# A change to a kernel

A Trainium2 kernel in raw Bass. Each change is traced through the code before it is run; then its result is given, and at the end why.

## The inputs

From the reference program:

~~~python
kernel_name = 'mk_gnn_preln_d4_gnn_r16_a83d61'
~~~

The reference program's inputs, by name, type and shape:

~~~text
x: float32 [3125, 128]
src: int32 [50000]
dst: int32 [50000]
edge_weight: float32 [50000]
L0_gnn_W0: float32 [128, 64]
L0_gnn_b0: float32 [64]
L0_gnn_W1: float32 [128, 64]
L0_gnn_b1: float32 [64]
L0_gnn_fc0: float32 [64, 1]
L0_gnn_bf0: float32 [1]
L0_gnn_fc1: float32 [64, 1]
L0_gnn_bf1: float32 [1]
L1_gnn_W_lin: float32 [128, 128]
L1_gnn_b_lin: float32 [128]
L1_gnn_W_att: float32 [256, 4]
L1_gnn_b_att: float32 [4]
L2_gnn_Wq1: float32 [128, 512]
L2_gnn_bq1: float32 [512]
L2_gnn_Wk1: float32 [128, 512]
L2_gnn_bk1: float32 [512]
L2_gnn_Wv1: float32 [128, 512]
L2_gnn_bv1: float32 [512]
L2_gnn_Ws1: float32 [128, 512]
L2_gnn_bs1: float32 [512]
L2_gnn_Wq2: float32 [512, 256]
L2_gnn_bq2: float32 [256]
L2_gnn_Wk2: float32 [512, 256]
L2_gnn_bk2: float32 [256]
L2_gnn_Wv2: float32 [512, 256]
L2_gnn_bv2: float32 [256]
L2_gnn_Ws2: float32 [512, 128]
L2_gnn_bs2: float32 [128]
L3_gnn_ln_gamma: float32 [128]
L3_gnn_ln_beta: float32 [128]
L3_gnn_W: float32 [128, 256]
L3_gnn_b: float32 [128]
~~~

## The kernel

This version passes the check below. Parts that the changes do not touch are left out, as marked.

~~~python
import concourse.bass as bass
from concourse import mybir
from contextlib import ExitStack
class Steps:
    def __init__(self, eng, sem, i, per, first=0):
        self.eng, self.sem, self.start, self.per, self.n = eng, sem, i * per + first, per, 0
    def did(self, ins):
        self.n += 1
        ins.then_inc(self.sem, 1)
    def link(self, ins):
        self.did(ins)
        self.eng.wait_ge(self.sem, self.start + self.n)
    def end(self):
        assert self.n == self.per, (self.n, self.per)
def gnn_stack(nc, a, out):
    f32, bf16, i32 = mybir.dt.float32, mybir.dt.bfloat16, mybir.dt.int32
    ALU, ACT, AX = mybir.AluOpType, mybir.ActivationFunctionType, mybir.AxisListType.X
    ds = bass.ds
    x_in, src_in, dst_in, w_in = a["x"], a["src"], a["dst"], a["edge_weight"]
    P, F = 128, 128
    N, E = x_in.shape[0], src_in.shape[0]
    NB = -(-N // P)
    NFULL = N // P
    NREST = N - NFULL * P
    NP = NB * P
# ... lines 26 to 37 left out
    CB = 5
    CH = NB // CB
    CN = CB * P
    BIG = float(2.0 ** 120)
    NG = J // HU
# ... lines 43 to 46 left out
    with ctx:
        def sb(name, shape, dt=f32):
            return ctx.enter_context(nc.sbuf_tensor(name, shape, dt))
# ... lines 50 to 74 left out
        ident = sb("ident", [P, P])
# ... lines 76 to 80 left out
        def view(base, at, shape, dt=f32):
# ... lines 82 to 93 left out
        def carve(at, shape, dt=f32):
            return view(work, at, shape, dt)
        accf = acc[:, :, :].rearrange("p a b -> p (a b)")
# ... lines 97 to 105 left out
        zero_b = carve(9664, [512], bf16)
# ... lines 107 to 109 left out
        ohTq = carve(4480, [2, HU * P], bf16)
        ohw = carve(4480, [4, 512])
# ... lines 112 to 117 stand in the diff
        ohhi1 = carve(5120, [2, HU * 26])
        pick1 = carve(5568, [HU * 104])
# ... lines 120 to 125 left out
        earlier = carve(7296, [2, HU * P], bf16)
# ... lines 127 to 188 left out
        hs = carve(0, [CB, F])
        xc = carve(640, [CB, F])
        sq = carve(1280, [CB, F])
        hT = carve(1920, [CN])
        vs = carve(2560, [CB, F])
        h_all, hn_all, msg_all = (accf[:, n * NP:(n + 1) * NP].rearrange("p (b f) -> p b f", f=F) for n in range(3))
        bst = view(accf, 3 * NP, [NB, 6])
        mean_var = view(accf, 3 * NP + 160, [NB, 2])
        dev, inv, shift = (accf[:, 3 * NP + 224 + 32 * n:3 * NP + 224 + 32 * n + NB] for n in range(3))
        st = sb("st", [P, 64])
        ps = ctx.enter_context(nc.psum_tensor("ps", [P, 8, 512], f32))
        psf = ps[:, :, :].rearrange("p a b -> p (a b)")
        psum_blocks = psf[:, 0:NP].rearrange("p (b f) -> p b f", f=P)
        node1 = sb("node1", [P, NB, 16])
# ... lines 203 to 206 left out
        rest = view(accf, 12000, [NB, 4])
        pE = sb("pE", [P, 2, HU, 4])
        zE = sb("zE", [P, 2, HU, 4])
        aS = sb("aS", [P, 2 * HU, 4])
        xl = bigf[:, 0:NP].rearrange("p (b f) -> p b f", f=F)
# ... lines 212 to 219 stand in the diff
        bl2 = rec_s_words[:, 0:896]
        flags = rec_s_words[:, 896:896 + 12 * NB].rearrange("p (b f) -> p b f", f=12)
        bv_part = carve(6528, [512], bf16)
        wlin = h2T[:, 384:512]
# ... lines 224 to 229 stand in the diff
        ws1 = sb("ws1", [P, 512])
        qk_rows = sb("qk_rows", [P, 4, 129])
        bq1T = sb("bq1T", [P, 4])
# ... lines 233 to 236 left out
        w3 = h2T[:, 1440:1696]
        wqT = carve(4608, [4, P])
        wkT = view(h2T, 1696, [4, 129])
        qk_w = wq1
        wq2 = [view(wq1, 0, [2, 256]), view(bigf, 3 * NP + CB * 512, [2, 256])]
# ... lines 242 to 245 left out
        rows3 = sb("rows3", [P, 4, 128])
# ... lines 247 to 272 left out
        s_wT = sem("weights_transposed")
        s_wTe = sem("weights_transposed_copied")
        NWT = 38
# ... lines 276 to 284 stand in the diff
            return t[ds(i * CN, CN), :].rearrange("(b p) f -> p b f", p=P)
        made = {}
        def ph(name):
            if name not in made:
                made[name] = sem(name)
            return made[name]
        rounds = {n: r for r, n in enumerate(("L0h1", "L0h2", "L1C", "L2A", "L2D", "L2F", "L3"))}
        rel_rounds = {n: r for r, n in enumerate(("L1", "L1C", "L2A", "L2D"))}
        EARLIER = {"L0h2": 1, "L3": 2, "L2D": 1}
        SHARED = {"L0h1": "sum", "L0h2": "sum", "L3": "sum", "L2A": "dot", "L2D": "dot"}
        RING = {"L0h2": 0, "L1C": 1, "L2A": 2, "L2C": 3, "L2D": 4, "L2F": 5}
        CLOSED = {"L0h1": 1, "L0h2": 2, "L1C": 3, "L2F": 4, "L3": 5}
# ... lines 297 to 305 stand in the diff
        FILLED = {"n2": 0, "n2b": CH, "late": 2 * CH, "n3": 2 * CH + G}
        ROWS = {"n0": 0, "n2": 16 * CH, "n2b": 32 * CH, "n3": 48 * CH}
        FREE = {"n2": 1, "n2b": 2, "n3": 3}
        ROOTD = float(F) ** -0.5
# ... lines 310 to 320 left out
        def sig(name, what):
            return ph(SHARED.get(name, name) + what)
        def credit(eng, name, what, n):
            if name not in EARLIER:
                eng.sem_inc(sig(name, what), n)
# ... lines 326 to 356 left out
        def _(sp):
            sp.wait_ge(s_pad, 1)
            for to, edges, loaded in ((kI, src_in, ph("sources_loaded")), (oI, dst_in, s_key), (wF, w_in, s_key)):
                sp.dma_start(to[:, 0:JM], edges[0:P * JM].rearrange("(p j) -> p j", j=JM)).then_inc(loaded, 16)
                sp.dma_start(to[0:EP, JM:JE], edges[P * JM:E].rearrange("(p j) -> p j", j=HU)).then_inc(loaded, 16)
# ... lines 362 to 366 left out
            def key_rows(o):
                sp.wait_ge(ph("keyT_written"), 16 * o + 16)
                with sp.Fori(0, NG // 2) as i:
                    for s in (0, 1):
                        sp.wait_ge(ph("key_rows_used"), o * NG + i * 2 + s + 1)
                        at = ds(i * 2 * HU + s * HU, HU)
                        sp.dma_start(loB[:, s, :], loT_dram[o][at, :].rearrange("t e -> (t e)").partition_broadcast(P)).then_inc(s_rowsB[s], 16)
# ... lines 374 to 404 left out
            with sp.Fori(0, CH) as i:
                sp.wait_ge(ph("n0_evac"), i + 2)
                sp.dma_start(table_rows(t_v0, i), vs).then_inc(ph("node_rows"), 16)
                sp.wait_ge(ph("node_rows"), ROWS["n0"] + i * 16 + 16)
# ... lines 409 to 532 left out
        def _(pool):
# ... lines 534 to 549 left out
            def scatter(o):
                def slots(i, h, free):
# ... lines 552 to 557 left out
                    at = slice(h * HU, (h + 1) * HU)
# ... lines 559 to 669 left out
        def _(dve):
            V = nc.vector
            flow = Steps(dve, ph("flow"), 0, 0)
# ... lines 673 to 742 left out
            def rows_of_edges(o):
# ... lines 744 to 754 left out
                def mask(i, s):
                    g = o * NG + i * 2 + s
                    dve.wait_ge(ph("compared"), g + 1)
                    V.tensor_tensor(earlier[:, s, :].rearrange("p (k e) -> p k e", e=P), psf[:, s * 1024:s * 1024 + HU * P].rearrange("p (k e) -> p k e", e=P),
                                    lower.unsqueeze(1).to_broadcast([P, HU, P]), ALU.mult).then_inc(ph("masked"), 1)
                def then(i, s):
# ... lines 761 to 775 left out
                    V.scalar_tensor_tensor(rowI[o][:, ds(i * 2 * HU + s * HU, HU)], low_, float(TP), high_, ALU.mult, ALU.add).then_inc(ph("rows_ready"), 1)
# ... lines 777 to 796 left out
            def layer_norm(s, xin, root_ready, to=hs):
                s.link(V.tensor_reduce(st[:, 0:CB], xin, AX, ALU.add))
                s.link(V.tensor_scalar(st[:, 8:8 + CB], st[:, 0:CB], 1.0 / F, None, ALU.mult))
                s.link(V.tensor_tensor(xc, xin, st[:, 8:8 + CB].unsqueeze(2).to_broadcast([P, CB, F]), ALU.subtract))
                s.link(V.tensor_tensor(sq, xc, xc, ALU.mult))
                s.link(V.tensor_reduce(st[:, 16:16 + CB], sq, AX, ALU.add))
                s.link(V.tensor_scalar(st[:, 24:24 + CB], st[:, 16:16 + CB], 1.0 / F, 1e-5, ALU.mult, ALU.add))
                root_ready()
                s.link(V.reciprocal(st[:, 40:40 + CB], st[:, 32:32 + CB]))
                s.link(V.tensor_tensor(to, xc, st[:, 40:40 + CB].unsqueeze(2).to_broadcast([P, CB, F]), ALU.mult))
# ... lines 807 to 809 left out
            def sweep_one_hots(name, o, weighted):
                def half(i, h):
                    dve.wait_ge(sig(name, "_product"), nth(name, i, h) + 1)
                    s = h % 2
                    at = slice(s * HU, (s + 1) * HU)
                    if weighted:
                        one_hots(ohm[:, at, :], o, i, h).then_inc(sig(name, "_plain"), 1)
                        dve.wait_ge(sig(name, "_plain"), nth(name, i, h) + 1)
                        w = rec[o][:, tiles_of(i, h), 2:3].to_broadcast([P, HU, P])
                        V.tensor_tensor(oh[:, at, :], ohm[:, at, :], w, ALU.mult).then_inc(sig(name, "_onehot"), 1)
                    else:
                        one_hots(oh[:, at, :], o, i, h).then_inc(sig(name, "_onehot"), 1)
# ... lines 822 to 833 left out
            dve.sem_inc(ph("node_turned"), 1)
            with dve.Fori(0, CH) as i:
                s = Steps(dve, ph("node_dve"), i, NLN, DONE["n0"])
                dve.wait_ge(ph("node_turned"), TURNED["n0"] + i + 1)
                layer_norm(s, x[:, ds(i * CB, CB), :], lambda: dve.wait_ge(ph("node_root"), ROOTS["n0"] + i + 1))
# ... lines 839 to 849 left out
            dve.wait_ge(ph("node_rows"), ROWS["n0"] + 16 * CH)
# ... lines 851 to 855 left out
            V.memset(zero_b, 0.0).then_inc(ph("sums_zero"), 1)
            sweep_one_hots("L0h1", 0, True)
            dve.wait_ge(ph("closed"), CLOSED["L0h1"])
# ... lines 859 to 861 left out
            def encode(hop, agg, dg):
# ... lines 863 to 868 left out
                link(V.reciprocal(r, t))
                link(V.tensor_tensor(r, r, m, ALU.mult))
                link(V.tensor_tensor(y, agg, bc(r, 64), ALU.mult))
                link(V.tensor_tensor(y, y, brow[:, 0:1, hop * 64:hop * 64 + 64].to_broadcast([P, NB, 64]), ALU.add))
                link(V.tensor_tensor(q, y, brow[:, 1:2, hop * 64:hop * 64 + 64].to_broadcast([P, NB, 64]), ALU.mult))
# ... lines 874 to 880 left out
            dve.wait_ge(s_w0, 128)
            encode(0, acc[:, :, 0:64], acc[:, :, 128])
# ... lines 883 to 888 stand in the diff
            bv_all, bv_now, bv_out = bv4[:, :, :].rearrange("p h f -> p (h f)"), bv_part[0:12, :], bv12[:, :, :].rearrange("p h f -> p (h f)")
            for n in range(3):
# ... lines 891 to 893 left out
                if n == 0:
                    link(V.tensor_scalar(bv_out, bv_now, third[:, 0:1], None, ALU.mult))
# ... lines 896 to 915 stand in the diff
                    lk_(V.tensor_copy(parts[n], value))
                    if n < 2:
                        lk_(V.tensor_tensor(value, value, parts[n], ALU.subtract))
            for table, values in ((node12, node1[:, :, 12:16]), (node11, node1[:, :, 0:4])):
# ... lines 920 to 925 left out
            def scores_first(i, h):
# ... lines 927 to 934 left out
                V.tensor_tensor(hi, bc(dhiF[:, tiles_of(i, h)], NB),
                                bval[:, 0:NB].unsqueeze(1).to_broadcast([P, HU, NB]), ALU.is_equal).then_inc(ph("L1_high"), 1)
# ... lines 937 to 1055 left out
            link(V.memset(zero_b, 0.0))
# ... lines 1057 to 1059 left out
            link(V.tensor_tensor(xl, xl, bc(tmN[:, :], F), ALU.mult))
            link(V.tensor_tensor(x[:, :, :], x[:, :, :], xl, ALU.add))
            ahead(dve, messages_first, messages)
            dve.wait_ge(ph("closed"), CLOSED["L1C"])
            link(V.tensor_tensor(x[:, :, :], x[:, :, :], psum_blocks, ALU.add))
# ... lines 1065 to 1085 stand in the diff
                    V.tensor_tensor(big[:, i * CB + b, :].rearrange("p (h f) -> p h f", f=F), ps[:, 2 + b, :].rearrange("p (h f) -> p h f", f=F),
                                    qk_rows[:, :, 0:F], ALU.add).then_inc(ph("n2_evac"), 1)
                V.tensor_tensor(node1[:, i * CB:(i + 1) * CB, 0:4], ps[:, 7, 0:CB * 4].rearrange("p (b f) -> p b f", f=4),
                                qk_rows[:, :, F].unsqueeze(1).to_broadcast([P, CB, 4]), ALU.add).then_inc(ph("n2_evac"), 1)
            statistics("n2")
# ... lines 1091 to 1093 left out
            link(V.tensor_copy(rest, node1[:, :, 0:4]))
# ... lines 1095 to 1143 left out
            def first_head(i, h, k):
# ... lines 1145 to 1149 left out
                V.tensor_tensor(ohw[:, k % 4:k % 4 + 2, 0:P], ohm[:, s * HU + k:s * HU + k + 2, :],
                                relw[:, s, k:k + 2, 1:2].to_broadcast([P, 2, P]), ALU.mult).then_inc(ph("L2C_onehot"), 1)
            def values_l2c(i, h, nxt):
# ... lines 1153 to 1155 left out
                def add(k):
                    dve.wait_ge(ph("L2C_product"), m * HU + k + 1 + 4)
                    part = acc[:, ds(blocks[k], 1), :]
                    V.tensor_tensor(part, part, ps[:, k % 4, :].unsqueeze(1), ALU.add).then_inc(ph("L2C_added"), 1)
# ... lines 1160 to 1242 left out
            dve.sem_inc(ph("scored"), 1)
            softmax(2, 1, 2, False)
# ... lines 1245 to 1251 stand in the diff
                m = half_no(i, h)
                dve.wait_ge(ph("L2F_product"), m + 1)
# ... lines 1254 to 1268 left out
            dve.wait_ge(ph("closed"), CLOSED["L2F"])
            link(V.tensor_tensor(x[:, :, :], x[:, :, :], psum_blocks, ALU.add))
            dve.sem_inc(ph("node_turned"), 1)
# ... lines 1272 to 1274 left out
            for i in range(CH):
                part = slice(i * CB, (i + 1) * CB)
                dve.wait_ge(ph("node_normed"), NORMED["n3b"] + (i + 1) * CB)
# ... lines 1278 to 1283 left out
            for i in range(CH):
                part = slice(i * CB, (i + 1) * CB)
                dve.wait_ge(ph("node_mm"), MM["n3"] + i + 1)
# ... lines 1287 to 1293 left out
            dve.wait_ge(ph("closed"), CLOSED["L3"])
            dve.sem_inc(ph("node_turned"), 1)
            for i in range(CH):
                part = slice(i * CB, (i + 1) * CB)
                V.tensor_tensor(acc[:, part, 0:F], psum_blocks[:, part, :], bc(sums[:, part, 3], F), ALU.mult).then_inc(ph("node_dve"), 1)
            for i in range(CH):
                part, at = slice(i * CB, (i + 1) * CB), 1024 + 2048 * (i % 2)
                dve.wait_ge(ph("node_mm"), MM["n4"] + i + 1)
                V.tensor_tensor(x[:, part, :], x[:, part, :], psf[:, at:at + CN].rearrange("p (b f) -> p b f", f=F),
                                ALU.add).then_inc(ph("node_dve"), 1)
        @block.scalar
        def _(act):
            A = nc.scalar
            act.sem_inc(ph("counts_kept"), 2)
            def keep_counts(o):
                act.wait_ge(ph("keyT_turned"), o + 1)
                A.activation(loTs[0:JQ, :, :].rearrange("p q e -> p (q e)"), ps[0:JQ, 7, :], ACT.Copy).then_inc(ph("keyT_copied"), 1)
                with act.Fori(0, NG // 2) as i:
                    for s in (0, 1):
                        act.wait_ge(ph("counted"), o * NG + i * 2 + s + 3)
                        A.activation(counts[:, :, ds(i * 2 * HU + s * HU, HU)],
                                     ps[:, 4 + s, 0:HU * NB].rearrange("p (k b) -> p b k", b=NB), ACT.Copy).then_inc(ph("counts_kept"), 1)
            def high_bases(o):
                act.wait_ge(ph("sort_steps"), SORTED["bases"] + o * 4)
                with act.Fori(0, NG // 2) as i:
                    for s in (0, 1):
                        act.wait_ge(ph("found"), o * NG + i * 2 + s + 1)
                        A.activation(base_hi[:, s, :].rearrange("p (k b) -> p k b", b=NB), bases_of(i, s),
                                     ACT.Copy).then_inc(ph("base_high"), 1)
            keep_counts(0)
            high_bases(0)
            act.sem_inc(ph("node_mm"), 1)
            act.sem_inc(ph("node_stored"), 1)
            with act.Fori(0, CH) as i:
                act.wait_ge(ph("node_dve"), DONE["n0"] + i * NLN + VAR)
                A.activation(st[:, 32:32 + CB], st[:, 24:24 + CB], ACT.Sqrt).then_inc(ph("node_root"), 1)
                act.wait_ge(ph("node_turned"), TURNED["n0"] + i + 2)
                act.wait_ge(ph("node_mm"), MM["n0"] + i + 1)
                A.activation(hT, psf[:, 0:CN], ACT.Copy).then_inc(ph("node_hT"), 1)
                act.wait_ge(ph("node_mm"), MM["n0"] + i + 2)
                act.wait_ge(ph("node_stored"), STORED["n0"] + i + 1)
                A.activation(vs.rearrange("p b f -> p (b f)"), psf[:, 1024:1024 + CN], ACT.Copy).then_inc(ph("n0_evac"), 1)
# ... lines 1336 to 1339 left out
            A.activation(relTs[0:TQ, :, :].rearrange("p q e -> p (q e)"), ps[0:TQ, 7, :], ACT.Copy).then_inc(s_rele, 1)
            act.wait_ge(s_relp, 2)
            A.activation(dloTs[0:TQ, :, :].rearrange("p q e -> p (q e)"), ps[0:TQ, 6, :], ACT.Copy).then_inc(s_rele, 1)
            act.wait_ge(s_w0, 128)
            for hop in (0, 1):
                act.wait_ge(ph("l0e_sum"), hop + 1)
                A.activation(l0_small[:, 4, 0:NB], l0_small[:, 3, 0:NB], ACT.Sigmoid,
                             bias=bf_b[:, hop:hop + 1]).then_inc(ph("l0e_gate"), 1)
            act.wait_ge(s_wt, NWT * 16)
            act.wait_ge(s_wT, 1)
# ... lines 1350 to 1355 stand in the diff
            A.activation(qk_w[:, 0:384].rearrange("p (h f) -> p h f", f=F), three[:, :, 0:F], ACT.Copy)
            A.activation(qk_w[:, 384:512], ps[:, 6, 0:F], ACT.Copy)
# ... lines 1358 to 1373 stand in the diff
                act.wait_ge(ph("sm_ends_turned"), n + 1)
                A.activation(rows[0:H, 0, 0:TQ], ps[0:H, 5, 0:TQ], ACT.Copy)
                A.activation(rows[0:H, 1, 0:TQ], ps[0:H, 5, P:P + TQ], ACT.Copy).then_inc(ph("sm_ends_copied"), 1)
# ... lines 1377 to 1379 left out
                if not show:
                    for h in range(H):
                        act.wait_ge(ph("sm_returned"), (0, 0, 4)[n] + h + 1)
                        A.activation(alpha[:, :, h].rearrange("p (r q) -> p q r", q=4),
                                     ps[:, h, 0:T].rearrange("p (q r) -> p q r", q=4), ACT.Copy, scale=factor).then_inc(ph("sm_back"), 1)
# ... lines 1385 to 1387 left out
            A.activation(relTs[0:TQ, :, :].rearrange("p q e -> p (q e)"), ps[0:TQ, 7, :], ACT.Copy).then_inc(s_rele, 1)
            def exp_l1c(i, h):
# ... lines 1390 to 1402 stand in the diff
                act.wait_ge(ph("node_turned"), TURNED["n2"] + i + 2)
                A.activation(h2T[:, i * CN:(i + 1) * CN], psf[:, 0:CN], ACT.Copy).then_inc(ph("node_hT"), 1)
            root("n2")
            norm("n2", 0, h_all, ACT.Relu, x)
            for i in range(CH):
                if i + 1 < CH:
                    norm("n2", i + 1, h_all, ACT.Relu, x)
# ... lines 1410 to 1423 left out
            def weigh_heads(i, h):
# ... lines 1425 to 1428 left out
                for k in range(HU):
                    act.wait_ge(ph("L2C_product"), m * HU + k + 1)
                    for hd in (0,) * (k >= HU - 2) + (1, 2) + (3,) * (k in BY_ACT):
                        ins = A.activation(ohw[:, k % 4, hd * P:(hd + 1) * P], ohm[:, s * HU + k, :], ACT.Copy,
                                           scale=relw[:, s, k, 1 + hd:2 + hd])
                    ins.then_inc(ph("L2C_scaled"), 1)
            each_half(act, weigh_heads)
            def keep_flags(i):
                act.wait_ge(ph("n2b_fl"), i + 1)
                A.activation(flT[0:12, i % 2, :], psf[0:12, 1024:1024 + CN], ACT.Copy).then_inc(ph("n2b_flT"), 1)
            act.wait_ge(ph("kept"), KEPT["L2C"])
            keep_flags(0)
            for i in range(CH):
                for h in range(4):
                    act.wait_ge(ph("n2b_o"), i * 4 + h + 1)
                    at = 2048 - 1024 * (h % 2)
                    A.activation(acc[:, i * CB:(i + 1) * CB, h * P:(h + 1) * P], psf[:, at:at + CN].rearrange("p (b f) -> p b f", f=P),
                                 ACT.Relu, bias=bs1T[:, h:h + 1]).then_inc(ph("n2b_h1"), 1)
# ... lines 1447 to 1449 left out
            def late_in(i, n):
                act.wait_ge(ph("late_evac"), i * 2 + n + 1)
                A.activation(late_h[:, n, :].unsqueeze(1), acc[:, ds(i * 2 + n, 1), :], ACT.Copy).then_inc(ph("late_in"), 1)
# ... lines 1453 to 1459 left out
            A.activation(sums[:, :, 0], deg[1][:, :], ACT.Sqrt).then_inc(ph("deg_root"), 1)
            def scale_l2f(i, h):
# ... lines 1462 to 1465 left out
                for k in range(HU):
                    act.wait_ge(ph("L2F_taken"), m * HU + k + 1)
                    A.activation(mixed[:, k % 4, :], ring256[:, h * HU + k, 0:F], ACT.Copy,
                                 scale=relw[:, s, k, 1:2]).then_inc(ph("L2F_scaled"), 1)
# ... lines 1470 to 1476 left out
            for i in range(CH):
                act.wait_ge(ph("node_turned"), TURNED["n3"] + i + 2)
                A.activation(h2T[:, i * CN:(i + 1) * CN], psf[:, 0:CN], ACT.Copy).then_inc(ph("node_hT"), 1)
            for i in range(CH):
                act.wait_ge(ph("node_turned"), TURNED["n4"] + i + 2)
                A.activation(h2T[:, i * CN:(i + 1) * CN], psf[:, 2048 * (i % 2):2048 * (i % 2) + CN], ACT.Copy).then_inc(ph("node_hT"), 1)
        @block.tensor
        def _(pe):
# ... lines 1485 to 1505 left out
            def find(o):
                def compare(i, s):
# ... lines 1508 to 1510 left out
                    for k in range(HU):
                        at = s * 1024 + k * P
# ... lines 1513 to 1515 left out
                def add_up(i, s):
# ... lines 1517 to 1520 left out
                    for k in range(HU):
                        to = ps[:, 4 + s, k * NB:(k + 1) * NB]
                        tile, part = slice(k * P, (k + 1) * P), slice(k * NB, (k + 1) * NB)
                        M.matmul(to, ohTl[:, s, tile], base_hi[:, s, part], start=True, stop=False)
                        M.matmul(to, ohTl[:, s, tile], base_lo[:, s, part], start=False, stop=False)
                        last = M.matmul(to, earlier[:, s, tile], ohhi[:, s, part], start=False, stop=True)
                    last.then_inc(ph("found"), 1)
                end = NG // 2 - 1
# ... lines 1529 to 1531 left out
                with pe.Fori(0, end) as i:
                    add_up(i, 1)
                    compare(i + 1, 0)
                    add_up(i + 1, 0)
                    compare(i + 1, 1)
# ... lines 1537 to 1543 stand in the diff
                return last
            def sweep_sums(name, o, width, degrees=False):
                product = sig(name, "_product")
                credit(pe, name, "_product", 2)
                banks = 8 if degrees else 7
                open_sums(banks, True)
# ... lines 1550 to 1565 left out
                open_sums(banks, False).then_inc(ph("closed"), 1)
# ... lines 1567 to 1575 left out
            with pe.Fori(0, CH) as i:
                pe.wait_ge(ph("node_dve"), DONE["n0"] + i * NLN + NLN)
                for b in range(CB):
                    last = M.transpose(psf[:, b * P:(b + 1) * P], hs[:, b, :], ident[:, :])
                last.then_inc(ph("node_turned"), 1)
                pe.wait_ge(ph("node_hT"), HT["n0"] + i + 1)
# ... lines 1582 to 1585 left out
                last.then_inc(ph("node_mm"), 1)
# ... lines 1587 to 1589 left out
            def rel_transpose(v, bank):
                for q in range(4):
                    last = M.transpose(ps[0:TQ, bank, q * P:(q + 1) * P], v[:, q * TQ:(q + 1) * TQ], ident[:, :])
# ... lines 1593 to 1597 left out
            rel_transpose(dloF, 6)
            pe.wait_ge(s_rele, 2)
            pe.wait_ge(ph("sums_zero"), 1)
# ... lines 1601 to 1610 stand in the diff
                                    start=True, stop=True)
                return last
            def by_nodes(at, pairs):
                for c, w in ((0, 512), (512, CN - 512)):
                    for n, (wt, mv) in enumerate(pairs):
                        last = M.matmul(psf[:, at + c:at + c + w], wt, mv(c, w), start=n == 0, stop=n == len(pairs) - 1)
                return last
            pe.wait_ge(s_wt, NWT * 16)
            pe.wait_ge(ph("node_turned"), TURNED["n1"] + 1)
            for h in range(4):
                M.transpose(ps[:, 7, h * P:(h + 1) * P], wq1[:, h * P:(h + 1) * P], ident[:, :])
# ... lines 1622 to 1648 stand in the diff
                s = h % 2
                m = half_no(i, h)
# ... lines 1651 to 1653 left out
                for k in range(HU):
                    bank, at = 2 * s + k // 4, (k % 4) * 104
                    for c in range(3):
                        M.matmul(ps[:, bank, at:at + 100].rearrange("p (b f) -> p b f", f=4), ohTd[:, s, k * P:(k + 1) * P],
                                 node12[:, :, c, :], start=c == 0, stop=c == 2)
                    for c in range(3):
                        last = M.matmul(ps[:, bank, at + 100:at + 104].rearrange("p (b c f) -> p b c f", b=1, c=1), ohTr[:, s, k * P:(k + 1) * P],
                                        node11[:, ds(blocks[k], 1), c:c + 1, :], start=c == 0, stop=c == 2)
# ... lines 1662 to 1664 left out
            def softmax(n, H, show):
# ... lines 1666 to 1675 left out
                M.transpose(ps[0:H, 5, P:P + TQ], keyR[0:TQ, XR - 1:XR].to_broadcast([TQ, H]), ident[0:TQ, 0:TQ]).then_inc(ph("sm_ends_turned"), 1)
                for part in (0, 1):
                    pe.wait_ge(ph("sm_local"), 2 * n + part + 1)
                    M.transpose(ps[0:H, 5, 2 * P:2 * P + TQ], tot[0:TQ, 0:H, XR - 1], ident[0:TQ, 0:TQ])
                    M.transpose(ps[0:H, 5, 3 * P:3 * P + TQ], tot[0:TQ, 0:H, 0], ident[0:TQ, 0:TQ]).then_inc(ph("sm_row_ends"), 1)
                    pe.wait_ge(ph("sm_carry"), 2 * n + part + 1)
                    M.transpose(ps[0:TQ, 6, 0:H], rows[0:H, 10, 0:TQ], ident[0:H, 0:H])
                    M.transpose(ps[0:TQ, 6, 8:8 + H], rows[0:H, 11, 0:TQ], ident[0:H, 0:H]).then_inc(ph("sm_carried"), 1)
# ... lines 1684 to 1704 left out
            for what in ("_product", "_looked"):
                pe.sem_inc(ph("L1C" + what), 2)
# ... lines 1707 to 1722 left out
            open_sums(7, False).then_inc(ph("closed"), 1)
            pe.wait_ge(ph("kept"), KEPT["L1C"])
            def turn_h(stage, i, h):
                pe.wait_ge(ph("node_normed"), NORMED[stage] + (i + 1) * CB)
                if i:
                    pe.wait_ge(ph("node_hT"), HT[stage] + i)
                for b in range(CB):
                    last = M.transpose(psf[:, b * P:(b + 1) * P], h[:, i * CB + b, :], ident[:, :])
                last.then_inc(ph("node_turned"), 1)
            turn_h("n2", 0, h_all)
            for i in range(CH):
                pe.wait_ge(ph("node_hT"), HT["n2"] + i + 1)
# ... lines 1735 to 1738 left out
                for b in range(CB):
                    nodes = h2T[:, i * CN + b * P:i * CN + (b + 1) * P]
                    M.matmul(ps[:, 7, b * 4:(b + 1) * 4], nodes, qk_b[:, :], start=True, stop=True)
                    M.matmul(ps[:, 2 + b, :], nodes, qk_w[:, :], start=True, stop=True).then_inc(ph("n2_qk"), 1)
            pe.wait_ge(ph("stage_free"), FREE["n2"])
# ... lines 1744 to 1831 left out
            with pe.Fori(0, G - 1) as i:
# ... lines 1833 to 1840 left out
            softmax(2, 2, False)
            pe.wait_ge(ph("sums_zero"), 3)
# ... lines 1843 to 1849 stand in the diff
                pe.wait_ge(ph("L2F_onehot"), m + 1)
                for k in range(HU):
                    pe.wait_ge(ph("L2F_mixed"), m * HU + k + 1)
                    M.matmul(psum_blocks[:, ds(blocks[k], 1), :], ohv[:, (h % 2) * HU + k, :], mixed[:, k % 4, :].unsqueeze(1),
                             start=False, stop=False).then_inc(ph("L2F_taken"), 1)
# ... lines 1855 to 1861 stand in the diff
                pe.wait_ge(ph("node_hT"), HT["n3b"] + i + 1)
                if i:
                    pe.wait_ge(ph("n3_rows"), CH + i)
                by_block(w3T[:, 0, :], h2T[:, i * CN:(i + 1) * CN]).then_inc(ph("node_mm"), 1)
            pe.wait_ge(ph("sums_zero"), 4)
            sweep_sums("L3", 1, F)
            def turn_sums(i):
                pe.wait_ge(ph("node_dve"), DONE["n4"] + (2 if i == 0 else CH))
                if i >= 2:
                    pe.wait_ge(ph("node_hT"), HT["n4"] + i - 1)
                for b in range(CB):
                    at = 2048 * (i % 2) + b * P
                    last = M.transpose(psf[:, at:at + P], acc[:, i * CB + b, 0:F], ident[:, :])
                last.then_inc(ph("node_turned"), 1)
            def times_w3(i):
                pe.wait_ge(ph("node_hT"), HT["n4"] + i + 1)
                if i >= 2:
                    pe.wait_ge(ph("node_dve"), DONE["n4"] + CH + i - 1)
                for b in range(CB):
                    at = 1024 + 2048 * (i % 2) + b * P
                    last = M.matmul(psf[:, at:at + P], h2T[:, i * CN + b * P:i * CN + (b + 1) * P], w3T[:, 1, :], start=True, stop=True)
                last.then_inc(ph("node_mm"), 1)
# ... lines 1884 to 1904 left out
~~~

## The check

Each version is built for the chip and then run in the instruction-level simulator with its race detector on. The run must end, and the outputs must be finite and agree with the reference within bounds. A version can fail by a data race, a semaphore race, a deadlock, NaN or inf, wrong values, a read of memory that it has not written, or a refusal by the build. The simulator fills memory that was never written with NaN and refuses most reads of bytes that still belong to an earlier tile.

## Change 1, to the kernel above

~~~diff
--- before.py
+++ after.py
@@ -112,6 +112,7 @@
         prod = carve(5504, [4, 512])
         ohv = carve(8192, [2 * HU, P])
         mixed = carve(10240, [4, P])
+        zero_f = carve(10752, [512], bf16)
         ohTr = carve(0, [2, HU * P], bf16)
         ohTd = carve(2048, [2, HU * P], bf16)
         dloB = carve(4096, [2, HU * P], bf16)
@@ -212,8 +213,8 @@
         q2 = bigf[:, 0:2 * NP].rearrange("p (b f) -> p b f", f=256)
         s2 = bigf[:, 2 * NP:3 * NP].rearrange("p (b f) -> p b f", f=F)
         kv = bigf[:, 3 * NP:3 * NP + CB * 512].rearrange("p (b f) -> p b f", f=512)
-        xlT = carve(3200, [CN])
-        qT = carve(3840, [2, CN])
+        hT_all = accf[:, NP:2 * NP]
+        wlinT = carve(5120, [P])
         flT = carve(5120, [2, CN], bf16)
         wk2 = carve(7552, [4, 256])
         rec_s_words = rec[0][:, :, :].rearrange("p t w -> p (t w)")
@@ -224,6 +225,7 @@
         watt = sb("watt", [P, 8])
         blinT = sb("blinT", [P, 1])
         battb = sb("battb", [P, 4])
+        att_rows = sb("att_rows", [P, 8])
         wq1 = sb("wq1", [P, 512])
         wk1 = h2T[:, 928:1440]
         wv1 = sb("wv1", [P, 512])
@@ -276,9 +278,8 @@
         block = ctx.enter_context(nc.Block())
         NLN = 9
         VAR = 6
-        N1 = NLN + 3
         DONE, at_ = {}, 0
-        for stage, per in (("n0", NLN), ("n1", N1), ("n4", 2)):
+        for stage, per in (("n0", NLN), ("n4", 2)):
             DONE[stage] = at_
             at_ += CH * per
         def table_rows(t, i):
@@ -297,9 +298,9 @@
         KEPT = {"L0h1": 1, "L1C": 2, "L2C": 3}
         SCORED = {"L1": 1, "L2A": 2, "L2D": 3}
         TURNED = {"n0": 0, "n1": CH + 1, "n2": 2 * (CH + 1), "n3": 3 * (CH + 1), "n4": 4 * (CH + 1)}
-        ROOTS = {"n0": 0, "n1": CH, "n2": 2 * CH, "n3": 2 * CH + 1}
-        NORMED = {"n2": 0, "n3": NB, "n3b": 2 * NB}
-        VARS = {"n2": 0, "n3": 1, "n3b": 2}
+        ROOTS = {"n0": 0, "statistics": CH}
+        NORMED = {"n1": 0, "n2": NB, "n3": 2 * NB, "n3b": 3 * NB}
+        VARS = {"n1": 0, "n2": 1, "n3": 2, "n3b": 3}
         HT = {"n0": 0, "n1": CH, "n2": 2 * CH, "n3b": 3 * CH, "n4": 4 * CH}
         MM = {"n0": 0, "n1": CH + 1, "n3": 2 * CH + 1, "n4": 3 * CH + 1}
         STORED = {"n0": 0, "n2": CH + 1, "n2b": 2 * CH + 2, "late": 3 * CH + 3, "n3": 3 * CH + 3 + G}
@@ -883,6 +884,21 @@
             sweep_one_hots("L0h2", 0, True)
             dve.wait_ge(ph("closed"), CLOSED["L0h2"])
             encode(1, psum_blocks[:, :, 0:64], psum_blocks[:, :, 64])
+            def statistics(stage, wait=None):
+                for b in range(NB):
+                    if wait is not None:
+                        dve.wait_ge(ph("node_normed"), wait + b + 1)
+                    flow.did(V.bn_stats(bst[:, b, :], (x if wait is None else h_all)[:, b, :]))
+                dve.wait_ge(ph("flow"), flow.start + flow.n)
+                for b in range(NB):
+                    flow.did(V.bn_aggr(mean_var[:, b, :], bst[:, b, :]))
+                dve.wait_ge(ph("flow"), flow.start + flow.n)
+                link(V.tensor_scalar(dev, mean_var[:, :, 1], 1e-5, None, ALU.add))
+                dve.sem_inc(ph("node_stats"), 1)
+                dve.wait_ge(ph("node_root"), ROOTS["statistics"] + VARS[stage] + 1)
+                link(V.reciprocal(inv, dev))
+                link(V.scalar_tensor_tensor(shift, mean_var[:, :, 0], -1.0, inv, ALU.mult, ALU.mult))
+                dve.sem_inc(ph("node_stats"), 1)
             dve.wait_ge(s_wt, NWT * 16)
             for n in range(3):
                 link(V.tensor_reduce(third[:, n:n + 1], ident[0:12, 4 * n:4 * n + 4], AX, ALU.add))
@@ -896,20 +912,18 @@
                 else:
                     link(V.scalar_tensor_tensor(bv_out, bv_now, third[:, n:n + 1], bv_out, ALU.mult, ALU.add))
             dve.sem_inc(ph("node_turned"), 1)
-            with dve.Fori(0, CH) as i:
-                s = Steps(dve, ph("node_dve"), i, N1, DONE["n1"])
-                dve.wait_ge(ph("node_turned"), TURNED["n1"] + i + 1)
-                layer_norm(s, x[:, ds(i * CB, CB), :], lambda: dve.wait_ge(ph("node_root"), ROOTS["n1"] + i + 1))
-                s.link(V.tensor_scalar(hs, hs, 0.0, None, ALU.max))
+            statistics("n1")
+            dve.wait_ge(s_wTe, 2)
+            link(V.tensor_tensor(att_rows[:, 0:4], att_rows[:, 0:4], battb[:, :], ALU.add))
+            scores_of = ps[:, 7, 0:NB * 8].rearrange("p (b f) -> p b f", f=8)
+            for i in range(CH):
+                part = slice(i * CB, (i + 1) * CB)
                 dve.wait_ge(ph("node_mm"), MM["n1"] + i + 1)
-                s.link(V.tensor_tensor(xl[:, ds(i * CB, CB), :], psf[:, 1024:1024 + CN].rearrange("p (b f) -> p b f", f=F),
-                                       rows3[:, 3:4, :].to_broadcast([P, CB, F]), ALU.add))
-                dve.wait_ge(ph("n1_att"), i + 1)
-                pa = psf[:, 3072:3072 + CB * 8].rearrange("p (b f) -> p b f", f=8)
-                s.link(V.tensor_tensor(node1[:, ds(i * CB, CB), 0:4], pa[:, :, 0:4],
-                                       battb[:, :].unsqueeze(1).to_broadcast([P, CB, 4]), ALU.add))
-                s.link(V.tensor_copy(node1[:, ds(i * CB, CB), 12:16], pa[:, :, 4:8]))
-                s.end()
+                link(V.tensor_tensor(xl[:, part, :], psum_blocks[:, part, :], rows3[:, 3:4, :].to_broadcast([P, CB, F]), ALU.add))
+                link(V.tensor_tensor(node1[:, part, 0:4], scores_of[:, part, 0:4],
+                                     att_rows[:, 0:4].unsqueeze(1).to_broadcast([P, CB, 4]), ALU.add))
+                link(V.tensor_tensor(node1[:, part, 12:16], scores_of[:, part, 4:8],
+                                     att_rows[:, 4:8].unsqueeze(1).to_broadcast([P, CB, 4]), ALU.add))
             link(V.memset(ohhi1, 1.0))
             def split(lk_, parts, value):
                 for n in range(3):
@@ -1065,21 +1079,6 @@
             dve.sem_inc(ph("kept"), 1)
             dve.sem_inc(ph("node_turned"), 1)
             dve.sem_inc(ph("node_stored"), 1)
-            def statistics(stage, wait=None):
-                for b in range(NB):
-                    if wait is not None:
-                        dve.wait_ge(ph("node_normed"), wait + b + 1)
-                    flow.did(V.bn_stats(bst[:, b, :], (x if wait is None else h_all)[:, b, :]))
-                dve.wait_ge(ph("flow"), flow.start + flow.n)
-                for b in range(NB):
-                    flow.did(V.bn_aggr(mean_var[:, b, :], bst[:, b, :]))
-                dve.wait_ge(ph("flow"), flow.start + flow.n)
-                link(V.tensor_scalar(dev, mean_var[:, :, 1], 1e-5, None, ALU.add))
-                dve.sem_inc(ph("node_stats"), 1)
-                dve.wait_ge(ph("node_root"), ROOTS["n2"] + VARS[stage] + 1)
-                link(V.reciprocal(inv, dev))
-                link(V.scalar_tensor_tensor(shift, mean_var[:, :, 0], -1.0, inv, ALU.mult, ALU.mult))
-                dve.sem_inc(ph("node_stats"), 1)
             def keep_n2(i):
                 for b in range(CB):
                     dve.wait_ge(ph("n2_qk"), i * CB + b + 1)
@@ -1245,7 +1244,7 @@
             link(V.tensor_scalar(sums[:, :, 3], deg[0][:, :], 1.0, None, ALU.max))
             V.tensor_scalar(deg[1][:, :], deg[1][:, :], 1.0, None, ALU.max).then_inc(ph("deg_ready"), 1)
             dve.wait_ge(ph("sm_back"), 6)
-            link(V.memset(zero_b, 0.0))
+            link(V.memset(zero_f, 0.0))
             dve.sem_inc(ph("sums_zero"), 1)
             def mix(i, h):
                 s = h % 2
@@ -1350,6 +1349,7 @@
             A.activation(wqT[:, :, :].rearrange("p h f -> p (h f)"), ps[:, 7, :], ACT.Copy, scale=ROOTD)
             A.activation(wkT[:, :, 0:F], ps[:, 6, :].rearrange("p (h f) -> p h f", h=4), ACT.Copy)
             A.activation(bq1T[:, :], bq1T[:, :], ACT.Copy, scale=ROOTD)
+            A.activation(wlinT, ps[:, 5, 256:384], ACT.Copy)
             A.activation(w3T[:, :, :].rearrange("p a b -> p (a b)"), ps[:, 5, 0:256], ACT.Copy).then_inc(s_wTe, 1)
             act.wait_ge(s_wT, 2)
             three = ps[:, 7, 0:387].rearrange("p (h f) -> p h f", f=129)
@@ -1358,16 +1358,22 @@
             A.activation(qk_b[:, 0:3], three[:, :, F], ACT.Copy)
             A.activation(qk_b[:, 3:4], ps[:, 6, F:129], ACT.Copy)
             A.activation(qk_rows[:, 0:3, :].rearrange("p h f -> p (h f)"), ps[:, 5, 0:387], ACT.Copy)
+            A.activation(watt[:, :], ps[:, 6, 258:266], ACT.Copy)
+            A.activation(att_rows[:, :], ps[:, 6, 266:274], ACT.Copy)
             A.activation(qk_rows[:, 3, :], ps[:, 6, 129:258], ACT.Copy).then_inc(s_wTe, 1)
-            act.sem_inc(ph("n1_xlT"), 1)
-            with act.Fori(0, CH) as i:
-                act.wait_ge(ph("node_dve"), DONE["n1"] + i * (NLN + 3) + VAR)
-                A.activation(st[:, 32:32 + CB], st[:, 24:24 + CB], ACT.Sqrt).then_inc(ph("node_root"), 1)
+            def root(stage):
+                act.wait_ge(ph("node_stats"), VARS[stage] * 2 + 1)
+                A.activation(dev, dev, ACT.Sqrt).then_inc(ph("node_root"), 1)
+                act.wait_ge(ph("node_stats"), VARS[stage] * 2 + 2)
+            def norm(stage, i, to, what, x_):
+                for b in range(i * CB, (i + 1) * CB):
+                    A.activation(to[:, b, :], x_[:, b, :], what, bias=shift[:, b:b + 1], scale=inv[:, b:b + 1]).then_inc(ph("node_normed"), 1)
+            root("n1")
+            for i in range(CH):
+                norm("n1", i, h_all, ACT.Relu, x)
+            for i in range(CH):
                 act.wait_ge(ph("node_turned"), TURNED["n1"] + i + 2)
-                act.wait_ge(ph("n1_xlT"), i + 1)
-                A.activation(hT, psf[:, 0:CN], ACT.Copy).then_inc(ph("node_hT"), 1)
-                act.wait_ge(ph("n1_xlT"), i + 2)
-                A.activation(xlT, psf[:, 2048:2048 + CN], ACT.Identity, bias=blinT[:, 0:1]).then_inc(ph("n1_xlTe"), 1)
+                A.activation(hT_all[:, i * CN:(i + 1) * CN], psf[:, i * CN:(i + 1) * CN], ACT.Copy).then_inc(ph("node_hT"), 1)
             def softmax(n, H, show, factor=1.0):
                 act.wait_ge(ph("sm_keys_turned"), n + 1)
                 A.activation(keyR[0:TQ, :], ps[0:TQ, 4, :], ACT.Copy).then_inc(ph("sm_keys_copied"), 1)
@@ -1390,13 +1396,6 @@
                 act.wait_ge(ph("L1C_dve"), half_no(i, h) * 5 + 3)
                 A.activation(pE[:, h % 2, :, 0:4], zE[:, h % 2, :, :], ACT.Exp).then_inc(ph("L1C_exp"), 1)
             each_half(act, exp_l1c)
-            def root(stage):
-                act.wait_ge(ph("node_stats"), VARS[stage] * 2 + 1)
-                A.activation(dev, dev, ACT.Sqrt).then_inc(ph("node_root"), 1)
-                act.wait_ge(ph("node_stats"), VARS[stage] * 2 + 2)
-            def norm(stage, i, to, what, x_):
-                for b in range(i * CB, (i + 1) * CB):
-                    A.activation(to[:, b, :], x_[:, b, :], what, bias=shift[:, b:b + 1], scale=inv[:, b:b + 1]).then_inc(ph("node_normed"), 1)
             def keep_h2(i):
                 act.wait_ge(ph("node_normed"), NORMED["n2"] + (i + 1) * CB)
                 act.sem_inc(ph("node_filled"), 1)
@@ -1537,7 +1536,7 @@
                 add_up(end, 1)
                 pe.wait_ge(ph("sort_steps"), SORTED["ends"] + o * 4)
                 M.matmul(ps[:, 7, 0:T], ones[0:NB, :], flagT[0:NB, :], start=True, stop=True).then_inc(ph("map_ready"), 1)
-            def open_sums(banks, first):
+            def open_sums(banks, first, zero_b=zero_b):
                 for bank in range(banks):
                     w = P if bank >= 6 else 512
                     last = M.matmul(ps[:, bank, 0:w], zero_b[:, 0:P], zero_b[:, 0:w], start=first, stop=not first)
@@ -1601,10 +1600,6 @@
             sweep_sums("L0h1", 0, F, True)
             pe.wait_ge(ph("kept"), KEPT["L0h1"])
             sweep_sums("L0h2", 0, 65)
-            def transposes():
-                for b in range(CB):
-                    last = M.transpose(psf[:, b * P:(b + 1) * P], hs[:, b, :], ident[:, :])
-                return last
             def by_block(weights, turned=hT):
                 for b in range(CB):
                     last = M.matmul(psf[:, 1024 + b * P:1024 + (b + 1) * P], turned[:, b * P:(b + 1) * P], weights,
@@ -1622,27 +1617,30 @@
             for h in range(4):
                 M.transpose(ps[:, 6, h * P:(h + 1) * P], wk1[:, h * P:(h + 1) * P], ident[:, :])
             for h in range(2):
-                last = M.transpose(ps[:, 5, h * P:(h + 1) * P], w3[:, h * P:(h + 1) * P], ident[:, :])
-            last.then_inc(s_wT, 1)
+                M.transpose(ps[:, 5, h * P:(h + 1) * P], w3[:, h * P:(h + 1) * P], ident[:, :])
+            M.transpose(ps[:, 5, 256:384], wlin[:, :], ident[:, :]).then_inc(s_wT, 1)
             pe.wait_ge(s_wTe, 1)
             for h in range(4):
                 at = ps[:, 7, h * 129:(h + 1) * 129] if h < 3 else ps[:, 6, 0:129]
                 M.matmul(at, wqT[:, h, :], wkT[:, h, :], start=True, stop=True)
             for h in range(4):
                 at = ps[:, 5, h * 129:(h + 1) * 129] if h < 3 else ps[:, 6, 129:258]
-                last = M.matmul(at, bq1T[:, h:h + 1].to_broadcast([P, P]), wkT[:, h, :], start=True, stop=True)
-            last.then_inc(s_wT, 1)
+                M.matmul(at, bq1T[:, h:h + 1].to_broadcast([P, P]), wkT[:, h, :], start=True, stop=True)
+            M.matmul(ps[:, 6, 258:266], wlinT, watt[:, :], start=True, stop=True)
+            M.matmul(ps[:, 6, 266:274], blinT[:, 0:1].to_broadcast([P, P]), watt[:, :], start=True, stop=True).then_inc(s_wT, 1)
             pe.wait_ge(s_wTe, 2)
-            with pe.Fori(0, CH) as i:
-                pe.wait_ge(ph("node_dve"), DONE["n1"] + i * (NLN + 3) + NLN)
-                transposes().then_inc(ph("node_turned"), 1)
+            for i in range(CH):
+                pe.wait_ge(ph("node_normed"), NORMED["n1"] + (i + 1) * CB)
+                for b in range(i * CB, (i + 1) * CB):
+                    last = M.transpose(psum_blocks[:, b, :], h_all[:, b, :], ident[:, :])
+                last.then_inc(ph("node_turned"), 1)
+            for i in range(CH):
                 pe.wait_ge(ph("node_hT"), HT["n1"] + i + 1)
-                by_block(wlin[:, :]).then_inc(ph("node_mm"), 1)
-                by_nodes(2048, [(wlin[:, :], lambda c, w: hT[:, c:c + w])]).then_inc(ph("n1_xlT"), 1)
-                pe.wait_ge(ph("n1_xlTe"), i + 1)
-                for b in range(CB):
-                    last = M.matmul(psf[:, 3072 + b * 8:3072 + b * 8 + 8], xlT[:, b * P:(b + 1) * P], watt[:, :], start=True, stop=True)
-                last.then_inc(ph("n1_att"), 1)
+                for b in range(i * CB, (i + 1) * CB):
+                    nodes = hT_all[:, b * P:(b + 1) * P]
+                    M.matmul(ps[:, 7, b * 8:(b + 1) * 8], nodes, watt[:, :], start=True, stop=True)
+                    last = M.matmul(psum_blocks[:, b, :], nodes, wlin[:, :], start=True, stop=True)
+                last.then_inc(ph("node_mm"), 1)
             pe.sem_inc(ph("L1_found"), 2)
             pe.sem_inc(ph("L1_picked"), 2)
             def score(i, h):
@@ -1843,7 +1841,7 @@
             pe.wait_ge(ph("sm_back"), 6)
             pe.sem_inc(ph("L2F_product"), 2)
             pe.sem_inc(ph("L2F_taken"), 4)
-            open_sums(7, True)
+            open_sums(7, True, zero_f)
             def sums_f(i, h):
                 m = half_no(i, h)
                 blocks = blocks_of(1, i, h)
@@ -1855,7 +1853,7 @@
                 pe.wait_ge(ph("L2F_taken"), m * HU + HU + 4)
                 pe.sem_inc(ph("L2F_product"), 1)
             each_half(pe, sums_f)
-            open_sums(7, False).then_inc(ph("closed"), 1)
+            open_sums(7, False, zero_f).then_inc(ph("closed"), 1)
             for i in range(CH):
                 pe.wait_ge(ph("n3_rows"), i + 1)
                 turn_h("n3b", i, hn_all)
~~~

### Trace

1. Hunks in order.
   - `zero_f` is carved at 10752.
   - `xlT` and `qT` go. `hT_all` (second quarter of `accf`) and `wlinT` (5120) come, and so does `att_rows`.
   - `N1` goes, so `DONE["n4"]` shrinks. `ROOTS`, `NORMED` and `VARS` are renumbered.
   - DVE: `statistics` moves earlier. The n1 loop now reads `psum_blocks` and bank 7.
   - L2F zeroes `zero_f` instead of `zero_b`.
   - ACT: copies to `wlinT`, `watt` and `att_rows`; `root` and `norm` move; n1 becomes norms, then copies.
   - PE: `open_sums` takes `zero_b`; one transpose goes to bank 5 and two matmuls to bank 6. The n1 loops write `psum_blocks` and bank 7. L2F passes `zero_f`.

2. Sizes. The scoring matmul writes `at:at + 100` viewed with f=4, so NB = 25, CB = 5, CH = 5, CN = 640, NP = 3200. `bank = 2 * s + k // 4` with two banks per half gives HU = 8. `psum_blocks` is columns 0 to 3199: banks 0 to 5 whole and 128 columns of bank 6. Bank 7 takes 200 score columns. No matmul output crosses a bank.

3. Do the semaphore counts still meet?
   - `node_turned`: n1 starts at 6. The DVE adds 1 (7), and PE waits for `TURNED["n1"] + 1` = 7. Five transposing trips give 8 to 12. ACT waits for i + 8: 8, 10 in the middle, 12. The next base is 12.
   - `node_hT`: base 5, five increments, next base 10.
   - `node_mm`: base 6, DVE waits for 7 to 11, next base 11.
   - `node_root`: n0 gives 5, n1 waits for 6, n2 for 7.
   - `node_stats`: n1 uses 1 and 2, n2 uses 3 and 4.
   - `node_normed`: n1 ends at 25, which is `NORMED["n2"]`.
   - `node_dve`: n0 ends at 45, and `DONE["n4"]` is now 45.
   All agree, and no wait is left without its increment in the printed lines.

4. Is there a wait cycle in n1? ACT runs `root("n1")`, then 25 norms, without waiting for PE. PE transposes all five chunks on `node_normed` alone. ACT then copies, PE multiplies, DVE evacuates. The chain only runs forward.

5. Is the folded algebra right? `wlinT` holds the transpose of `wlin`, so the matmul with `wlinT` stationary gives `wlin @ watt`, 128 by 8. ACT writes it over `watt` after `s_wT` reaches 2, when both matmuls that read the old `watt` have finished. The broadcast `blinT` gives `blin @ watt` in every row. `battb` is added only to columns 0 to 3, as before. The scores equal the old ones.

6. Who else uses the new bytes? `wlinT` at 5120 to 5247 follows `wqT`, which ends at 5120. `ohhi1` overlaps it, but its memset follows the last `node_mm` wait, after PE has read `wlinT`. `h_all`, `hT_all` and `bst` are disjoint parts of `accf`. The printed last use of the first sums in `acc` is `encode(0, ...)`, earlier on the DVE. Bank 6 columns 258 to 273 adjoin 129 to 257. Each matmul there is a group alone, so clearing bits harms no partial sum.

7. L2F: `mixed` is 512 words from 10240 and ends at 10752, where `zero_f` starts, ending at 11008. The size of `work` and other users of those words are in lines left out. `ohv`, 2048 words from 8192, covered `zero_b` at 9664, so the swap takes the closing zero matmul off overwritten bytes. Whether `zero_b` is cleared again before `sweep_sums("L3", ...)` is also in lines left out.

8. Banks in n1: which engines touch one bank with nothing between them? Chunk i covers columns 640i to 640i + 639. Chunk 0 is bank 0 and the first 128 columns of bank 1. Chunk 1 is 640 to 1279, in banks 1 and 2. Chunk 2 is 1280 to 1919, banks 2 and 3. Chunk 4 is 2560 to 3199, banks 5 and 6. Neighbouring chunks share a bank in several places. In the removed loop the regions started at 0, 1024, 2048 and 3072, each on its own banks.

9. PE against ACT. After `node_hT` reaches 6, PE runs chunk 0, whose block 4 is written at 512 to 639 in bank 1. ACT may at that moment run its copy of chunk 1, `psf[:, i * CN:(i + 1) * CN]`, reading 640 to 1023 of bank 1. That copy needs only `node_turned` at 9, already reached. PE's wait is for copy 0, not copy 1. The bytes differ but the bank and quadrants are the same, with no order between them.

10. PE against DVE. `node_mm` at 7 releases the DVE for chunk 0. It reads 0 to 639, then bank 7 columns 0 to 39 twice. PE goes on to chunk 1 after waiting only for `HT["n1"] + 2`. It writes `ps[:, 7, b * 8:(b + 1) * 8]` for b = 5 to 9, columns 40 to 79 of bank 7, and block 5 at 640 to 767 of bank 1. Does anything hold PE until the DVE has read? The new PE loop has no wait on `flow` or `node_dve`; the old one waited on `node_dve` each trip. The middle trip is alike: DVE reads bank 7 columns 80 to 119 while PE writes 120 to 159. Only chunk 4 has no later matmul behind it.

11. Does disjointness of columns save this? The Trainium skill's PSUM page says two engines on one bank and 32-partition quadrant collide even at disjoint columns, and that the hardware neither arbitrates nor stalls. All accesses here span 128 partitions. The printed `turn_sums` waits for 2 evacuated chunks before writing columns 0 to 639, exactly what sharing bank 1 demands. The new loops have no such wait.

12. Is actual overlap likely? Every chunk's five block pairs begin with a bank 7 write, and the DVE makes two bank 7 reads per chunk after a 640-column read. With ACT's copies running ahead, PE flows on into the next chunk during these reads. Overlap is likely in bank 7, and at least unordered in bank 1.

13. Weighing: counts, algebra and aliases close. The remaining doubts are the unseen size of `work` and unseen L3 lines. The fault with printed evidence is the unordered sharing of PSUM banks in n1, first PE with ACT in bank 1, then PE with DVE in banks 1 and 7. The forecast is a failure reported as a PSUM bank conflict, a data race, provided the detector judges by bank rather than by bytes.

Verdict before the run: it fails with a data race (chance of passing: 27 in 100).

### Result

The version failed with a data race.

~~~text
PsumBankConflict: PSUM bank conflict (core 0): Activation READ(ps) and the earlier PE WRITE(ps) both use PSUM bank 1, partitions 0-31, and nothing orders them: the earlier instruction is PE instruction #6183 and engine Activation is only synchronized with PE instructions through #6180.
Prior Instruction I-13624 :  PE Matmult out=[dt.float32@ps_set+896:[[4096, 128], [1, 128]]] in=[dt.float32@ident_set:[[128, 128], [1, 128]], dt.float32@acc_set+896:[[12800, 128], [1, 128]]] start_tensor_calc=True stop_tensor_calc=True is_transpose=True tile_size=(128, 128) tile_position=(0, 0) 
Current Instruction I-10795 : ACT Activation wait:S[node_turned]>=8 out=[dt.float32@acc_set+3200:[[12800, 128], [1, 640]]] in=[dt.float32@ps_set:[[4096, 128], [1, 640]], 0, 1, 0] func=ActivationFunctionType.Copy  update:S[node_hT]++1
~~~

## Trying a fix

ACT's READ(ps) is the copy of chunk 0, columns 0 to 639, released by node_turned at 8. PE instruction #6183 is a transpose to column 896, the third block of chunk 1, and ACT is ordered only through #6180, chunk 0's last transpose. Chunk 0 ends in bank 1 and chunk 1 starts there. The added PE loop turns all chunks on node_normed alone, so the wait TURNED["n1"] + i + 2 leaves later writes unordered. The same slip stands twice more: HT["n1"] + i + 1 lets matmuls of chunk i meet the copy of chunk i + 1, and MM["n1"] + i + 1 lets DVE reads meet later matmuls in shared banks and bank 7. A repair must end each pass before the next engine enters. Waiting for all CH increments does this without moving regions.

~~~diff
--- before.py
+++ after.py
@@ -919,5 +919,5 @@
             for i in range(CH):
                 part = slice(i * CB, (i + 1) * CB)
-                dve.wait_ge(ph("node_mm"), MM["n1"] + i + 1)
+                dve.wait_ge(ph("node_mm"), MM["n1"] + CH)
                 link(V.tensor_tensor(xl[:, part, :], psum_blocks[:, part, :], rows3[:, 3:4, :].to_broadcast([P, CB, F]), ALU.add))
                 link(V.tensor_tensor(node1[:, part, 0:4], scores_of[:, part, 0:4],
@@ -1373,5 +1373,5 @@
                 norm("n1", i, h_all, ACT.Relu, x)
             for i in range(CH):
-                act.wait_ge(ph("node_turned"), TURNED["n1"] + i + 2)
+                act.wait_ge(ph("node_turned"), TURNED["n1"] + CH + 1)
                 A.activation(hT_all[:, i * CN:(i + 1) * CN], psf[:, i * CN:(i + 1) * CN], ACT.Copy).then_inc(ph("node_hT"), 1)
             def softmax(n, H, show, factor=1.0):
@@ -1636,5 +1636,5 @@
                 last.then_inc(ph("node_turned"), 1)
             for i in range(CH):
-                pe.wait_ge(ph("node_hT"), HT["n1"] + i + 1)
+                pe.wait_ge(ph("node_hT"), HT["n1"] + CH)
                 for b in range(i * CB, (i + 1) * CB):
                     nodes = hT_all[:, b * P:(b + 1) * P]
~~~

ACT now waits for node_turned at 12, PE for node_hT at 10 and DVE for node_mm at 11. Those are the totals that the stage reaches, so none waits for a missing increment, and transposes, copies, matmuls and evacuation follow each other in one direction. No address changes. The remaining risk is a second fault behind the first: L1 writes that meet the DVE's wider reads, or the unseen users of zero_f's bytes. A pass is likely. Chance of passing: 80 in 100.

The patched version passed the check.

The passing run confirms that the three waits together clear the check; no run tested any one of them alone, and the patched version was not run on a chip. The fault is cured with more order than needed. "A repair must end each pass" overstates it: order is owed where two engines share a bank. Given up are the per-chunk overlaps, such as copying chunk 0 while chunk 4 is turned. Bank 7 holds the scores of every chunk, so its reads must be ordered against all later score matmuls. The Vector engine's full wait does that; a PE wait for the reads of each chunk would do it too.

## Why change 1 failed

The deciding rule, from the message and the Trainium skill's PSUM page, is that order is owed per bank and quadrant, not per byte. Before the change, each trip used regions on separate banks, and PE began the next trip's transposes only after a `node_dve` wait that also covered the previous trip's evacuation.

A chip would be exposed too: the page reports `PSUM_COLLISION` and mostly wrong read data when a TensorE write and a ScalarE read overlap on one bank and quadrant, disjoint columns included. Not run on a chip.

The trace in hindsight. Steps 8 and 9 decided it: neighbouring chunks share banks with nothing between PE and ACT. The pair reported is earlier than the one in step 9: a transpose of chunk 1 against the copy of chunk 0, not a matmul of chunk 0 against the copy of chunk 1. Step 4 noted that the transposes run on `node_normed` alone, but closed on deadlock without asking about banks.

Step 7 rested partly on left-out lines, and step 12's "Overlap is likely" is a guess. The result settles the proviso of step 13 for PE and ACT: the detector judges by bank.

Step 10's pair, the Vector engine's reads of banks 1 and 7 against PE's later matmuls, was not reached by the failing run. The patched version orders it as well, by holding those reads until the last `node_mm` increment of the stage.

To carry over. When a serial loop becomes passes in which PE runs ahead of ACT or the Vector engine over one PSUM region, compute which bank each chunk starts and ends in. Where two chunks share a bank and a 32-partition quadrant, look for a wait that orders each later PE write, transposes included, after the other engine's read, or that orders the read after all those writes.
